# A change to a kernel

A Trainium2 kernel in raw Bass. Each change is traced through the code before it is run; then its result is given, and at the end why.

## The inputs

From the reference program:

~~~python
kernel_name = 'mk_early_fusion_embed_d1_tok_img768_r4_867a82'
~~~

The reference program's inputs, by name, type and shape:

~~~text
x: float32 [32, 3, 96, 96]
x_txt: int32 [32, 128]
L0_tok_stem_w: float32 [96, 3, 4, 4]
L0_tok_stem_b: float32 [96]
L0_tok_bn1_g: float32 [96]
L0_tok_bn1_b: float32 [96]
L0_tok_bn1_m: float32 [96]
L0_tok_bn1_v: float32 [96]
L0_tok_off_w: float32 [32, 96, 4, 4]
L0_tok_off_b: float32 [32]
L0_tok_dcn_w: float32 [192, 96, 4, 4]
L0_tok_dcn_b: float32 [192]
L0_tok_bn2_g: float32 [192]
L0_tok_bn2_b: float32 [192]
L0_tok_bn2_m: float32 [192]
L0_tok_bn2_v: float32 [192]
L0_txt_weight: float32 [50257, 192]
L0_attn_Wq: float32 [192, 192]
L0_attn_bq: float32 [192]
L0_attn_Wk: float32 [192, 192]
L0_attn_bk: float32 [192]
L0_attn_Wv: float32 [192, 192]
L0_attn_bv: float32 [192]
L0_attn_Wo: float32 [192, 192]
L0_attn_bo: float32 [192]
L0_ffn_w1: float32 [512, 192, 16]
L0_ffn_w2: float32 [192, 512, 16]
~~~

## The kernel

This version passes the check below. Parts that the changes do not touch are left out, as marked.

~~~python
from contextlib import ExitStack
import concourse.bass as bass
from concourse import mybir
ALU = mybir.AluOpType
ACT = mybir.ActivationFunctionType
F32 = mybir.dt.float32
F32R = mybir.dt.float32r
BF16 = mybir.dt.bfloat16
I32 = mybir.dt.int32
AX_X = mybir.AxisListType.X
P = 128
B = 32
D = 192
# ... lines 14 to 20 left out
VIS = HO * HO
TXT = 128
TOK = VIS + TXT
ROWS = TOK // 2
# ... lines 25 to 28 left out
PAIRS = B // 2
# ... lines 30 to 33 left out
RING = 4
# ... lines 35 to 39 left out
HEADS, DH = 12, 16
HG = HEADS // 4
HID = 512
# ... lines 43 to 46 left out
MAGIC = 12582912.0
# ... lines 48 to 53 left out
    def __init__(self, engine, sem, base=0):
        self.engine, self.sem, self.base, self.n = engine, sem, base, 0
# ... lines 56 to 63 left out
def memories(nc, stack):
    def sb(name, shape, dt=F32):
        return stack.enter_context(nc.sbuf_tensor(name, shape, dt))
    def ps(name, shape):
        return stack.enter_context(nc.psum_tensor(name, shape, F32))
    def sem(name):
        return stack.enter_context(nc.semaphore(name))
    return sb, ps, sem
def share(nc, stack, *groups):
    found = []
    for g, group in enumerate(groups):
        with ExitStack() as own:
            keep = stack if g == len(groups) - 1 else own
            found.append([keep.enter_context(nc.sbuf_tensor(name, shape, dt)) for name, shape, dt in group])
    return found
# ... lines 79 to 81 left out
        sb, ps, sem = memories(nc, stack)
# ... lines 83 to 86 left out
        self.high = [sb(f"attend_{k}_high", [P, 2, n], F32R) for k, n in sizes]
        self.low = [sb(f"attend_{k}_low", [P, 2, n], F32R) for k, n in sizes]
# ... lines 89 to 96 left out
        sb = memories(nc, stack)[0]
# ... lines 98 to 115 left out
class Text:
# ... lines 117 to 120 left out
    def __init__(self, nc, stack, txt_scr, table, room):
        sb, ps, sem = memories(nc, stack)
# ... lines 123 to 127 left out
        self.spare = room[:, (B + 2 * self.GROUP) * D:]
        self.amax, self.scale, self.rec = (sb(f"text_{k}", [P, self.GROUP]) for k in ("amax", "scale", "rec"))
        self.idx_in, self.emb_in = sem("text_index_in"), [sem(f"text_in{c}") for c in range(self.CHUNKS)]
        self.step, self.ready = sem("text_step"), sem("text_ready")
        self.out = [sem(f"text_out{u}") for u in range(2)]
    def form(self, nc, dve, c):
# ... lines 134 to 150 left out
        nc.vector.tensor_tensor(q, e, q, ALU.add).then_inc(self.ready, 1)
    def gather(self, pool, b):
        pool.indirect_dma_start(self.emb[:, b, :], None, self.table,
                                bass.IndirectOffsetOnAxis(self.idx[:, b:b + 1], 0)).then_inc(self.emb_in[b // self.GROUP], 16)
    def store(self, engine, c):
        engine.wait_ge(self.ready, c + 1)
# ... lines 157 to 172 left out
def stem_phase(nc, c, patches, stem_w, vec_in, ident_in, inv, shift, hT_all, by_pixel, room, pixel_out, pix_scr, text, txt_idx):
    UP = P // 2
    K1 = PATCH + 1
    with ExitStack() as stack:
        sb, ps, sem = memories(nc, stack)
# ... lines 178 to 192 left out
        patch_in = [sem(f"patch_in{u}") for u in range(RING)]
# ... lines 194 to 198 left out
        def _(sp):
# ... lines 200 to 217 left out
            def turn(t, u):
                sp.wait_ge(pix_done, 2 * (RING * t + u) + 2)
                load(RING * t + u + RING, u)
                results_out(RING * t + u, u)
            for p in range(PAIRS - RING):
                turn(p // RING, p % RING)
                for dst, src, done in c.loads[p:p + 1] if p < c.FIRST else ():
                    sp.dma_start(dst, src).then_inc(done, 16)
# ... lines 226 to 228 left out
        def _(pool):
# ... lines 230 to 240 left out
        def _(dve):
# ... lines 242 to 246 left out
            for i in range(2):
                nc.vector.tensor_scalar(w_rows[0:C1, i, 0:PATCH], w_rows[0:C1, i, 0:PATCH], inv[0:C1, 0:1], None,
                                        ALU.mult).then_inc(w_scaled, 1)
# ... lines 250 to 253 left out
            def pair(t, u):
                p = RING * t + u
                for i in range(2):
                    dve.wait_ge(chan_read, 2 * p + i + 1)
                    y = hT_all[0:C1, bass.ds((2 * p + i) * PIX, PIX)]
                    nc.vector.scalar_tensor_tensor(y, y, SLOPE, y, ALU.mult, ALU.max).then_inc(chan_ready, 1)
                for i in range(2):
                    dve.wait_ge(pix_read, 2 * p + i + 1)
                    y = by_pixel[u][0:PIXC, i, :]
                    nc.vector.scalar_tensor_tensor(y, y, SLOPE, y, ALU.mult, ALU.max).then_inc(pix_ready, 1)
# ... lines 264 to 267 left out
        def _(pe):
# ... lines 269 to 300 left out
        def _(act):
            def pair(t, u, first=False):
                p = RING * t + u
                for i in range(2):
                    act.wait_ge(chan_done, 2 * p + i + 1)
                    y = hT_all[0:C1, bass.ds((2 * p + i) * PIX, PIX)].rearrange("p (h n) -> p h n", h=2)
                    nc.scalar.activation(y, chan[0:C1, i, :, 0:PIX // 2], ACT.Copy).then_inc(chan_read, 1)
                for i in range(2):
# ... lines 309 to 311 left out
                    nc.scalar.activation(by_pixel[u][0:PIXC, i, :], pix[0:PIXC, i, 0:NPIXC * C1],
                                         ACT.Copy).then_inc(pix_read, 1)
# ... lines 314 to 318 left out
def offset_phase(nc, c, inv, shift, hT_all, pixel_out, room, pos_scr, text, chunks):
# ... lines 320 to 322 left out
    with ExitStack() as stack:
        sb, ps, sem = memories(nc, stack)
# ... lines 325 to 331 left out
        w_high, attend_ready = sem("attend_w_high"), sem("attend_consts")
# ... lines 333 to 338 left out
        def _(sp):
# ... lines 340 to 345 left out
            for u in range(RING):
                sp.wait_ge(pixel_out[u], 32 * (PAIRS // RING))
            sp.wait_ge(pos_out, 16 * NG)
        @block.scalar
        def _(act):
            for dst, src, done in c.loads[c.FIRST:]:
                act.dma_start(dst, src).then_inc(done, 16)
            act.wait_ge(c.attend_in, c.attend_count)
            for raw, high, low in zip(c.raw, c.high, c.low):
                nc.scalar.activation(high[:], raw[:, 0:2, :], ACT.Copy).then_inc(w_high, 1)
                nc.scalar.activation(low[:, 1, :], raw[:, 2, :], ACT.Copy).then_inc(w_high, 1)
        @block.gpsimd
        def _(pool):
# ... lines 359 to 364 left out
        def _(pe):
# ... lines 366 to 380 left out
        def _(dve):
            dve.wait_ge(c.offset_in, 64)
            for j in range(4):
                of = (inv, shift)[j // 2]
                nc.vector.tensor_scalar(diag[0:C1, j, :], c.ident[0:C1, 0:C1], of[0:C1, j % 2 + 1:j % 2 + 2], None,
                                        ALU.mult).then_inc(diag_ready, 1)
# ... lines 387 to 394 left out
            for n, (raw, high, low) in enumerate(zip(c.raw, c.high, c.low)):
                dve.wait_ge(w_high, 2 * n + 2)
                nc.vector.tensor_tensor(low[:, 0, :], raw[:, 0, :], high[:, 0, :].bitcast(F32),
                                        ALU.subtract).then_inc(attend_ready, 1)
                nc.vector.scalar_tensor_tensor(low[:, 1, :], low[:, 1, :].bitcast(F32), c.rest_low[:, 0:1], raw[:, 2, :],
                                               ALU.mult, ALU.add).then_inc(attend_ready, 1)
# ... lines 401 to 407 left out
def sample_phase(nc, c, front, spare, pos_scr, pix_scr, samp_all, text, chunks):
    S2 = SAMPLES // 2
    with ExitStack() as stack:
        sb, ps, sem = memories(nc, stack)
# ... lines 412 to 428 left out
        def _(sp):
# ... lines 430 to 441 left out
        def _(pool):
# ... lines 443 to 454 left out
        def _(dve):
            def weigh(t, u, first):
# ... lines 457 to 462 left out
                nc.vector.tensor_tensor(wt[0:PIXC, u], dy[u][0:PIXC],
                                        hx[u][0:PIXC, :].rearrange("p (a n) -> p a n", a=1)
                                        .to_broadcast([PIXC, NPIXC, SAMPLES]), ALU.mult).then_inc(weights, 1)
# ... lines 466 to 473 left out
        def _(act):
# ... lines 475 to 485 left out
            def store(t, u):
                act.wait_ge(product, 2 * t + u + 1)
                nc.scalar.activation(
                    samp_all[0:C1, :, bass.ds((2 * t + u) * VIS, VIS)],
                    acc[0:C1, u, :, 0:S2].rearrange("p h (k n) -> p h k n", n=VIS), ACT.Copy).then_inc(stored, 1)
# ... lines 491 to 499 left out
        def _(pe):
# ... lines 501 to 517 left out
def deform_phase(nc, c, w, samp_all, vis_scr, text, chunks):
    with ExitStack() as stack:
        sb, ps, sem = memories(nc, stack)
# ... lines 521 to 523 left out
        step = sem("deform_step")
# ... lines 525 to 528 left out
        def _(sp):
# ... lines 530 to 538 left out
        def _(pe):
            pe.wait_ge(c.dcn_in, 16)
            for t in range(VT):
                if t >= 4:
                    pe.wait_ge(step, 3 * (t - 4) + 1)
# ... lines 544 to 548 left out
        def _(dve):
# ... lines 550 to 566 left out
        last = s.mark(nc.vector.bn_aggr(mv[0:ROWS, n, :], stats[0:ROWS, n, :]))
# ... lines 568 to 577 left out
        last = nc.vector.tensor_scalar(xn[0:ROWS, n, 0:D], x[0:ROWS, n, :], mv[0:ROWS, n, 0:1],
                                       rstd[0:ROWS, n:n + 1], ALU.subtract, ALU.mult)
# ... lines 580 to 584 left out
class SplineFront:
    S1 = 6
    ROOM = 4 * 4 * HID
    def __init__(self, nc, stack):
        sb, ps, sem = memories(nc, stack)
# ... lines 590 to 605 left out
        self.outer_ready, self.inner_ready, self.v_ready = (sem(f"spline_{k}") for k in ("outer", "inner", "v_ready"))
        self.high_ready, self.low_ready = sem("spline_high_ready"), sem("spline_low_ready")
# ... lines 608 to 628 left out
    def norm_out(self, nc, dve, t, first=False):
# ... lines 630 to 633 left out
    def turn(self, nc, pe, xT, t, first=False):
# ... lines 635 to 648 left out
    def round_in(self, nc, n, src):
        nc.scalar.activation(n, src, ACT.Copy, bias=MAGIC).then_inc(self.n_ready, 1)
    def folds(self, nc, act, g, src, t):
        nc.scalar.activation(t, src, ACT.Abs, bias=self.fold[:, 0:1], scale=4.0).then_inc(self.fold_ready, 1)
        act.wait_ge(self.fold_ready, 2 * g + 1)
        nc.scalar.activation(t, t, ACT.Abs, bias=self.fold[:, 1:2]).then_inc(self.fold_ready, 1)
        act.wait_ge(self.fold_ready, 2 * g + 2)
        nc.scalar.activation(t, t, ACT.Abs, bias=self.fold[:, 2:3]).then_inc(self.t_ready, 1)
# ... lines 657 to 663 left out
    def high1(self, nc, act, g, a, b):
        act.wait_ge(self.v_ready, g + 1)
        nc.scalar.activation(a.bitcast(F32R), b, ACT.Copy).then_inc(self.high_ready, 1)
    def outer(self, nc, dve, g, a, t):
        dve.wait_ge(self.a2_ready, g + 1)
        nc.vector.scalar_tensor_tensor(a, t, 2.0, a, ALU.subtract, ALU.mult).then_inc(self.outer_ready, 1)
    def inner(self, nc, dve, g, b, t):
        dve.wait_ge(self.b2_ready, g + 1)
        nc.vector.scalar_tensor_tensor(b, t, 1.0, b, ALU.subtract, ALU.mult).then_inc(self.inner_ready, 1)
    def value(self, nc, dve, g, a, b):
        dve.wait_ge(self.outer_ready, g + 1)
        dve.wait_ge(self.inner_ready, g + 1)
        nc.vector.tensor_tensor(b, b, a, ALU.subtract).then_inc(self.v_ready, 1)
    def low1(self, nc, dve, g, t, a, b):
        dve.wait_ge(self.high_ready, g + 1)
        nc.vector.tensor_tensor(t.bitcast(F32R), b, a, ALU.subtract).then_inc(self.low_ready, 1)
def attend_phase(nc, c, front, a, vis_scr, txt_scr, h_scr, w_raw, w1_in, total_scr, rec_scr):
# ... lines 681 to 685 left out
    SUMS, PART = 48, HEADS * TOK // 48
    with ExitStack() as stack:
        sb, ps, sem = memories(nc, stack)
# ... lines 689 to 698 left out
        xh, xl, xr = (sb(f"attend_x_{k}", [P, PT], F32R) for k in ("high", "low", "rest"))
# ... lines 700 to 751 left out
        def load(engine, dst, done, t):
            b = bass.ds(2 * t, 2)
            rest = ROWS - VIS
            even, odd = dst[:, 0:4:2, :], dst[:, 1:4:2, :]
            engine.dma_start(even[0:VIS], vis[:, b, :]).then_inc(done, 16)
            engine.dma_start(even[VIS:ROWS], txt[0:rest, b, :]).then_inc(done, 16)
            engine.dma_start(odd[0:ROWS], txt[rest:TXT, b, :]).then_inc(done, 16)
        def leave(engine, t, u):
            engine.wait_ge(h_ready, 2 * t + 2)
            engine.dma_start(h_scr[bass.ds(t * PT, PT), :].rearrange("(n p) d -> p n d", p=ROWS),
                             h2[u][0:ROWS]).then_inc(h_out[u], 16)
        @block.sync
        def _(sp):
# ... lines 765 to 767 left out
            sp.dma_start(w_raw[:], a["w1"].rearrange("p i (h r) o -> p (i h) (r o)", h=2)).then_inc(w1_in, 16)
# ... lines 769 to 808 left out
        def _(pool):
# ... lines 810 to 829 left out
        def _(dve):
# ... lines 831 to 850 left out
            def low(at, count, dst, high, factor):
                bank, c = at
                cols = dst.shape[-1]
# ... lines 854 to 856 left out
            def low_x(t, i, at):
                bank, c = at
                dve.wait_ge(x_high, 3 * t + (1, 3)[i])
                dst, high = ((xl, xh), (xr, xr))[i]
                rows, to = ((slice(0, D0), slice(0, D0)), (slice(0, D1), slice(D1, P)))[i]
                nc.vector.tensor_tensor(dst[to, :], xb[rows, bank, 0:PT], high[rows, :].bitcast(F32),
                                        ALU.subtract).then_inc(emptied[bank], 1)
# ... lines 864 to 872 left out
            def weigh(t, i):
                dve.wait_ge(spread_in[i], 64 * t + 64)
                nc.vector.tensor_tensor(oT[i][:].rearrange("p g n -> p (g n)"), mixed[i][:], spread[i][:],
                                        ALU.mult).then_inc(weighed, 1)
# ... lines 877 to 964 left out
        def _(act):
            def turned(i, at):
# ... lines 967 to 969 left out
                for dst in ((xh,), (xr, xe))[i]:
                    nc.scalar.activation(dst[0:rows, :], xb[0:rows, bank, 0:PT], ACT.Copy).then_inc(x_high, 1)
            def high(dst, at):
                bank, c = at
                act.wait_ge(filled[bank], c + 1)
                nc.scalar.activation(dst, xb[:, bank, 0:dst.shape[-1]], ACT.Copy).then_inc(split, 1)
            def values(u, i, at):
                bank, c = at
                act.wait_ge(filled[bank], c + 1)
                nc.scalar.activation(va[u][0:ROWS, 2 * i:2 * i + 2, :, 0:DH],
                                     xb[0:ROWS, bank, 0:2 * D].rearrange("p (n h d) -> p n h d", n=2, d=DH),
                                     ACT.Copy).then_inc(emptied[bank], 1)
            def mix_out(a, i, at, first):
# ... lines 983 to 986 left out
                nc.scalar.activation(mixed[i][:], xb[:, bank, 0:SC], ACT.Copy).then_inc(emptied[bank], 1)
# ... lines 988 to 1063 left out
        def _(pe):
# ... lines 1065 to 1085 left out
            def project(high, low, g, at):
# ... lines 1087 to 1092 left out
                nc.tensor.matmul(y, low[0:D1 + 2, 1, c], xe[0:D1 + 2, :], start=False,
                                 stop=True).then_inc(filled[bank], 1)
            def values(i, at):
                bank = claim(at)
                for n in range(2):
                    cols = slice((2 * i + n) * ROWS, (2 * i + n + 1) * ROWS)
                    y = xb[0:ROWS, bank, n * D:(n + 1) * D]
                    nc.tensor.matmul(y, xh[:, cols], wvh[:, 0, :], start=True, stop=False)
                    nc.tensor.matmul(y, xh[:, cols], wvl[:, 0, :], start=False, stop=False)
                    nc.tensor.matmul(y, xl[:, cols], wvh[:, 0, :], start=False, stop=False)
                    nc.tensor.matmul(y, xr[:, cols], wvh[:, 1, :], start=False, stop=False)
                    last = nc.tensor.matmul(y, xe[0:D1 + 2, cols], wvl[0:D1 + 2, 1, :], start=False, stop=True)
                last.then_inc(filled[bank], 1)
            def queries_scores(a, u, i, q, first=False):
# ... lines 1107 to 1109 left out
                for g in range(HG):
                    for k in (k1[u], k2[u]):
                        for j in range(2):
                            r = slice(64 * h + 32 * j, 64 * h + 32 * j + 32)
                            nc.tensor.matmul(sc[0:ROWS, j, g * SPAN:(g + 1) * SPAN],
                                             q1[u][r, g, i * TOK + n * ROWS:i * TOK + (n + 1) * ROWS],
                                             k[r, g, i * TOK + FROM[n]:i * TOK + FROM[n] + SPAN],
                                             start=(g == 0 and k is k1[u]), stop=False)
                add_mask(sc, n, [(2 * h + j, j) for j in range(2)], True).then_inc(by_query, 1)
            def add_mask(scores, n, tiles, stop):
                for p in range(3):
                    for row, bank in tiles:
                        r = slice(32 * row, 32 * row + 32)
# ... lines 1123 to 1127 left out
                        else:
                            rows, groups = of.ap[0], of.ap[1]
                            to = bass.AP(tensor=of.tensor, offset=of.offset,
# ... lines 1131 to 1137 left out
            def keys_scores(a, u, i, c, most, first=False):
                if not (first and c == 0):
                    pe.wait_ge(exped, 2 * a + c)
                for g in range(HG):
                    for k in (k1[u], k2[u]):
                        for j in range(4):
                            r = slice(32 * j, 32 * j + 32)
                            nc.tensor.matmul(tp[0:ROWS, j, g * SPAN:(g + 1) * SPAN],
                                             k[r, g, i * TOK + c * ROWS:i * TOK + (c + 1) * ROWS],
                                             q1[u][r, g, i * TOK + FROM[c]:i * TOK + FROM[c] + SPAN],
                                             start=(g == 0 and k is k1[u]), stop=False)
# ... lines 1149 to 1151 left out
                for g in range(HG):
                    for j in range(4):
                        r = slice(32 * j, 32 * j + 32)
# ... lines 1155 to 1166 left out
            def mix(a, u, i, c, at):
                bank = claim(at) if c == 0 else at[0]
                pe.wait_ge(exped, 2 * a + c + 1)
                for g in range(HG):
                    for j in range(4):
                        n = slice(0, TOK) if c == 0 else slice(FROM[c], TOK)
# ... lines 1173 to 1269 left out
                for u in range(2):
                    pair(tt, u)
            pair(PAIRS // 2 - 1, 0)
            pair(PAIRS // 2 - 1, 1, more=False)
# ... lines 1274 to 1280 stand in the diff
    HALVES = 8
    RING = 4
    HALF = S1 // 2
    HC = HALF * PT
# ... lines 1285 to 1308 stand in the diff
        hid = [sb(f"spline1_hid{m}", [P, PT]) for m in range(MC)]
# ... lines 1310 to 1323 stand in the diff
        f_ready, f_used = sem("spline_f_ready"), sem("spline_f_used")
        summed, emptied = sem("spline1_summed"), sem("spline1_emptied")
        hid_out = [sem(f"spline1_hid_out{m}") for m in range(MC)]
        x2_in = [sem(f"spline2_x_in{u}") for u in range(2)]
        h_in = [sem(f"spline2_h_in{u}") for u in range(2)]
        h_added, y_ready = sem("spline2_h_added"), sem("spline2_y_ready")
# ... lines 1330 to 1332 left out
        def _(sp):
            def reload(t):
                sp.wait_ge(xn_ready, t)
                front.load(sp, h_scr, t)
            def leave(t):
                for m in range(MC):
                    sp.wait_ge(emptied, MC * t + m + 1)
                    sp.dma_start(hid_scr[:, m, bass.ds(t * PT, PT)], hid[m][:]).then_inc(hid_out[m], 16)
            def load_x(q, u):
# ... lines 1342 to 1351 stand in the diff
            for m in range(MC):
                sp.wait_ge(hid_out[m], 16)
            for u in range(2):
                load_x(u, u)
            sp.wait_ge(xn_ready, PAIRS)
# ... lines 1357 to 1365 stand in the diff
            def move_h(q, u, more=True):
                sp.wait_ge(y_ready, q + 1)
                sp.dma_start(out[bass.ds(q * P, P), :], y[u]).then_inc(y_out[u], 16)
                if more:
# ... lines 1370 to 1373 left out
            leave(PAIRS - 1)
# ... lines 1375 to 1377 left out
            with sp.Fori(1, OT // 2 - 1) as tt:
# ... lines 1379 to 1390 left out
        def _(pool):
            with pool.Fori(2, PAIRS) as t:
# ... lines 1393 to 1395 left out
        def _(dve):
            def weight_low(j):
                dve.wait_ge(w_high_ready, j + 1)
                nc.vector.tensor_tensor(w_low[:, j, :], w_raw[:, j, :], w_high[:, j, :].bitcast(F32),
# ... lines 1400 to 1406 stand in the diff
                cols = slice(half * HC, (half + 1) * HC)
                if j == 0:
                    dve.wait_ge(low_ready, k + 1)
                if not (first and j < RING):
                    dve.wait_ge(f_used, HALVES * k + j - RING + 1)
                for part, v in enumerate((a_[u], t_[u])):
# ... lines 1413 to 1432 stand in the diff
                        if more2:
                            front.norm_out(nc, dve, k + 2)
# ... lines 1435 to 1467 stand in the diff
                    leave(tt - 1 if u == 0 else tt, q - 1, v, early)
            def leave(tt, q, u, early):
                dve.wait_ge(f_used, L1U * PAIRS + 4 * q + 4)
# ... lines 1471 to 1486 stand in the diff
            tile2(0, 1, early=True)
            tile2(1, 0, early=True)
            tile2(1, 1)
            with dve.Fori(2, OT // 2) as tt:
# ... lines 1491 to 1493 left out
            leave(OT // 2, OT - 1, 0, False)
        @block.scalar
        def _(act):
            def weight_high(j):
                act.wait_ge(w1_in, 16)
                nc.scalar.activation(w_high[:, j, :], w_raw[:, j, :], ACT.Copy).then_inc(w_high_ready, 1)
            def basis1(k, u, first=False):
                act.wait_ge(xT_ready, k + 1)
                if not first:
                    act.wait_ge(f_ready, L1F * (k - 1))
                n, t, a, b = (y[u][:, 0:C1_] for y in (n_, t_, a_, b_))
                front.positions(nc, act, xT, t, k)
                front.round_in(nc, n, t)
                front.folds(nc, act, k, t, t)
                front.square_outer(nc, act, k, a, t)
                front.square_inner(nc, act, k, b, t)
            def high1(k, u):
                front.high1(nc, act, k, a_[u][:, 0:C1_], b_[u][:, 0:C1_])
            def position(tt, q, u, dst):
                act.wait_ge(x2_in[u], 16 * tt + 16)
                for r in range(4):
                    nc.scalar.activation(dst[:, r * HID:(r + 1) * HID].rearrange("p (c n) -> p c n", c=CH), x2[u],
                                         ACT.Identity, bias=bias2[:, r:r + 1], scale=SPL_SCALE).then_inc(s_ready, 1)
                act.wait_ge(s_ready, S1 * PAIRS + 4 * q + 4)
            def before2(tt, q, u):
# ... lines 1519 to 1537 stand in the diff
                        act.wait_ge(summed, (MC - 1) * t + m + 1)
                    else:
                        act.wait_ge(f_used, HALVES * t + HALVES)
                    if not first:
                        act.wait_ge(hid_out[m], 16 * t)
                    nc.scalar.activation(hid[m][:], acc[:, m, 0:PT], ACT.Copy, scale=1.0 / 6.0).then_inc(emptied, 1)
            for j in range(HALVES):
# ... lines 1545 to 1547 left out
            def tile1(tt, u, first=False):
                k = 2 * tt + u
                empty(k - 2, first)
                basis1(k, u)
                high1(k, u)
            tile1(1, 0, True)
            tile1(1, 1)
            with act.Fori(2, PAIRS // 2) as tt:
                for u in range(2):
                    tile1(tt, u)
            empty(PAIRS - 2)
            act.wait_ge(f_ready, L1F * (PAIRS - 1))
            position(0, 0, 0, t_[0])
            front.round_in(nc, n_[0][:], t_[0][:])
            front.folds(nc, act, PAIRS, t_[0][:], t_[0][:])
            front.square_outer(nc, act, PAIRS, a_[0][:], t_[0][:])
# ... lines 1564 to 1573 stand in the diff
            empty(PAIRS - 1)
            weight2_high(3)
            high2(1, 1)
            def tile2(tt, u):
                q = 2 * tt + u
# ... lines 1579 to 1582 left out
            with act.Fori(1, OT // 2 - 1) as tt:
# ... lines 1584 to 1589 left out
        def _(pe):
            def layer1(k, first=False, more=True):
                for j in range(HALVES):
                    if first:
                        pe.wait_ge(w_low_ready, j + 1)
                    pe.wait_ge(f_ready, L1F * k + 2 * j + 2)
                    for m in range(MC):
                        if j == 0 and not first:
                            pe.wait_ge(emptied, MC * (k - 1) + m + 1)
                        for r in range(HALF):
                            start, stop = j == 0 and r == 0, j == HALVES - 1 and r == HALF - 1
                            at = r * HID + m * P
                            high, low = w_high[:, j, at:at + P], w_low[:, j, at:at + P]
                            x_high, x_low = (f[j % RING][:, part * HC + r * PT:part * HC + (r + 1) * PT]
                                              for part in range(2))
                            z = acc[:, m, 0:PT]
                            nc.tensor.matmul(z, high, x_high, start=start, stop=False)
                            nc.tensor.matmul(z, high, x_low, start=False, stop=False)
                            last = nc.tensor.matmul(z, low, x_high, start=False, stop=stop)
                        if j == HALVES - 1 and m < MC - 1:
                            last.then_inc(summed, 1)
                    last.then_inc(f_used, 1)
                    if j == (6 if first else 4) and more:
                        front.turn(nc, pe, xT, k + 2)
            def layer2(q, u, first=False):
                z = acc2[:, u, 0:D]
                for i in range(4):
# ... lines 1617 to 1636 stand in the diff
            layer1(0, True)
            with pe.Fori(1, PAIRS - 2) as k:
                layer1(k)
            layer1(PAIRS - 2, more=False)
            layer1(PAIRS - 1, more=False)
            for u in range(2):
                layer2(u, u, True)
            with pe.Fori(1, OT // 2) as tt:
# ... lines 1645 to 1647 left out
def program(nc, a, out):
    def scratch(name, *shape):
        return nc.dram_tensor(name, shape, F32, kind="Internal").ap()
    txt_scr = scratch("txt_scr", B * TXT, D)
    pos_scr = scratch("pos_scr", B, 2 * SAMPLES)
    pix_scr = scratch("pix_scr", B, PIXC, NPIXC * C1)
# ... lines 1654 to 1659 stand in the diff
        front = SplineFront(nc, stack)
        with ExitStack() as early:
            w_raw = memories(nc, early)[0]("spline1_weights_raw", [P, 8, 3 * HID])
            c = Constants(nc, early, a, front)
            flat = w_raw[:].rearrange("p a n -> p (a n)")
            w_dcn = flat[:, 0:TAPS * D].rearrange("p (k d) -> p k d", d=D)
            text = Text(nc, early, txt_scr, a["table"], flat[:, TAPS * D:])
            c.more = ((w_dcn[0:C1], a["dcn_w"], c.dcn_in),)
# ... lines 1668 to 1674 stand in the diff
        sb = memories(nc, outer)[0]
        inv, shift = sb("norm_scale", [P, 3]), sb("norm_shift", [P, 3])
        with ExitStack() as stack:
            c.stage(nc, stack, a)
# ... lines 1679 to 1681 left out
            by_pixel = [room[:, u * n:(u + 1) * n].rearrange("p (i n) -> p i n", i=2) for u in range(RING)]
            pixel_out = [sem(f"stem_pixel_out{u}") for u in range(RING)]
            stem_phase(nc, c, a["patches"], a["stem_w"], a["norm_vec"], a["identity"], inv, shift, hT_all,
                       by_pixel, room[:, RING * n:], pixel_out, pix_scr, text, a["txt_idx"])
            offset_phase(nc, c, inv, shift, hT_all, pixel_out, room[:, RING * (n + PADPIX):], pos_scr, text, (0,))
        with ExitStack() as stack:
            sb, ps, sem = memories(nc, stack)
            samp_all = sb("samples", [P, TAPS, B * VIS])
            sample_phase(nc, c, front, text.spare, pos_scr, pix_scr, samp_all, text, (1,))
            deform_phase(nc, c, w_dcn, samp_all, vis_scr, text, range(2, text.CHUNKS))
def layouts(i):
# ... lines 1693 to 1725 left out
    w1 = np.asarray(i["L0_ffn_w1"]).reshape(HID, D, 4, 4).transpose(1, 2, 3, 0)
    w1t = np.empty((P, 4, 6, HID), f32)
    w1t[:, :, 0:4] = w1[0:D0]
    w1t[0:D1, :, 4:6], w1t[D1:P, :, 4:6] = w1[D0:D, :, 0:2], w1[D0:D, :, 2:4]
    w2t = np.asarray(i["L0_ffn_w2"]).reshape(D, HID // P, P, 4, 4).transpose(2, 3, 4, 1, 0).reshape(P, 4, 16, D)
# ... lines 1731 to 1736 left out
    return {
        "w1": w1t,
        "w2": w2t,
# ... lines 1740 to 1773 left out
~~~

## The check

Each version is built for the chip and then run in the instruction-level simulator with its race detector on. The run must end, and the outputs must be finite and agree with the reference within bounds. A version can fail by a data race, a semaphore race, a deadlock, NaN or inf, wrong values, a read of memory that it has not written, or a refusal by the build. The simulator fills memory that was never written with NaN and refuses most reads of bytes that still belong to an earlier tile.

## Change 1, to the kernel above

~~~diff
--- before.py
+++ after.py
@@ -1274,7 +1274,7 @@
             for i in range(2):
                 project_out(2 * PAIRS - 2 + i, i, use(PAIRS, Y[i]))
                 keep_going(28, tp[:, 0, 0:HG * P])
-def spline_phase(nc, front, a, h_scr, hid_scr, out, w_raw, w1_in):
+def spline_phase(nc, front, a, h_scr, hid_scr, step_scr, out, w_raw, w1_in):
     S1 = 6
     W2X = 2 * D0
     MC = HID // P
@@ -1285,24 +1285,29 @@
     C1_ = S1 * PT
     CH = HID // P
     C2_ = 4 * HID
-    SPLIT = HID
-    L1F, L1U = 2 * HALVES, HALVES
+    SETS = 4
+    SPLIT = SETS * P
+    L1F, L1U, L2F = 2 * HALVES, HALVES, 9
+    PART = 384
+    HIGH_AT = HALVES * HALF * HID - 4 * SETS * D
     with ExitStack() as stack:
         sb, ps, sem = memories(nc, stack)
-        layer1_low = [("spline1_weights_low", [P, HALVES, HALF * HID], F32R)]
-        layer2_spare = ([(f"spline2_f_low{i}", [P, SPLIT], F32R) for i in range(RING)] +
-                        [(f"spline2_v_{k}{u}", [P, SPLIT], F32R) for k in ("high", "low") for u in range(2)] +
-                        [("spline2_s", [P, C2_], F32)] +
-                        [("spline2_weights_split", [P, 4, CH, 2, D], F32R)])
-        (w_low,), spare = share(nc, stack, layer1_low, layer2_spare)
-        f_low, v_high, v_low, s_ = spare[0:4], spare[4:6], spare[6:8], spare[8]
-        w2_split = spare[9]
-        (w2,), (w_high,) = share(nc, stack, [("spline2_weights", [P, 4, 4 * CH, D], F32)],
-                                 [("spline1_weights_high", [P, HALVES, HALF * HID], F32R)])
+        layer1_weights = [(f"spline1_weights_{k}", [P, HALVES, HALF * HID], F32R) for k in ("low", "high")]
+        raw_weights = [("spline2_under", [P, HALVES * HALF * HID], F32), ("spline2_weights_raw", [P, 4, SETS * D], F32)]
+        layer2_room = [(f"spline2_v_{k}{u}", [P, SPLIT], F32R) for k in ("high", "low") for u in range(2)] + [
+            ("spline2_s", [P, C2_], F32), ("spline2_f_low1", [P, SPLIT], F32R),
+            ("spline2_gap", [P, HIGH_AT - 5 * SPLIT - C2_], F32),
+            ("spline2_weights_split", [P, 2, 4, SETS * D], F32R), ("spline2_weights", [P, 4, 4 * CH - SETS, D], F32)]
+        (w_low, w_high), (_, w2_raw), spare = share(nc, stack, layer1_weights, raw_weights, layer2_room)
+        v_high, v_low, s_ = [y[:] for y in spare[0:2]], [y[:] for y in spare[2:4]], spare[4][:]
+        w2_split, w2 = spare[7:9]
         f, f2 = share(nc, stack, [(f"spline1_f{i}", [P, C2_], F32R) for i in range(RING)],
                       [(f"spline2_f_high{i}", [P, SPLIT], F32R) if n == 0 else
-                       (f"spline2_f{i}", [P, C2_ - SPLIT], F32) for i in range(RING) for n in range(2)])
-        f_high, f_rest = f2[0::2], f2[1::2]
+                       (f"spline2_f{i}", [P, C2_ - SPLIT], F32) for i in range(1, 4) for n in range(2)] +
+                      [(f"spline2_f_low{i}", [P, SPLIT], F32R) for i in range(2, 4)])
+        f_high, f_rest = (None, *f2[0:6:2]), (None, *f2[1:6:2])
+        f_low = (None, spare[5], *f2[6:8])
+        step_to, step_from = sb("spline2_step_to", [P, PART]), sb("spline2_step_from", [P, PART])
         n_, t_, a_, b_ = ([of, sb(f"spline_{k}1", [P, C2_])] for k, of in
                           (("n", front.n), ("t", front.t), ("a", front.a), ("b", front.b)))
         bias2, x, xn = front.bias2, front.x, front.xn
@@ -1310,14 +1315,19 @@
         acc = ps("spline1_acc", [P, MC, 512])
         xT = ps("spline1_xT", [P, 2, 512])
         acc2 = ps("spline2_acc", [P, 2, 512])
-        S_FREE, W2_LOW_FREE = HALVES * (PAIRS - 1) + 4, HALVES * PAIRS
+        S_FREE = HALVES * (PAIRS - 1) + 4
+        HIGH_FREE = [HALVES * (PAIRS - 1) - (-(HIGH_AT + (i + 1) * SETS * D) // (HALF * HID)) for i in range(4)]
+        RAW_FREE = [HALVES * (PAIRS - 1) - (-(i + 1) * SETS * D // (HALF * HID)) for i in range(4)]
+        REST_FREE = [HALVES * (PAIRS - 1) - (-(4 * SETS * D + (i + 1) * (4 * CH - SETS) * D) // (HALF * HID)) for i in range(4)]
+        w2_flat, step_flat = a["w2"].rearrange("p i r o -> p (i r o)"), step_scr.rearrange("p i r o -> p (i r o)")
         x2 = [xn[:].rearrange("p n d -> p (n d)")[:, u * HID:(u + 1) * HID].rearrange("p (c n) -> p c n", c=CH)
               for u in range(2)]
         h = [x[:, u, :] for u in range(2)]
         y = [x[:, 2 + u, :] for u in range(2)]
         w_high_ready, w_low_ready = sem("spline1_w_high"), sem("spline1_w_low")
-        w2_in = [sem(f"spline2_w_in{i}") for i in range(4)]
+        w2_in, w2_raw_in = ([sem(f"spline2_w_{k}{i}") for i in range(4)] for k in ("in", "raw_in"))
         w2_high_ready, w2_ready = sem("spline2_w_high"), sem("spline2_w_ready")
+        step_in, step_ready, step_out = (sem(f"spline2_step_{k}") for k in ("in", "ready", "out"))
         xn_ready, twice, xT_ready = front.xn_ready, front.twice, front.xT_ready
         s_ready, n_ready, v_ready = front.s_ready, front.n_ready, front.v_ready
         high_ready, low_ready = front.high_ready, front.low_ready
@@ -1342,10 +1352,28 @@
                 sp.dma_start(x2[u], hid_scr[:, :, bass.ds(q * P, P)]).then_inc(x2_in[u], 16)
             def load_h(q, u):
                 sp.dma_start(h[u], h_scr[bass.ds(q * P, P), :]).then_inc(h_in[u], 16)
+            def load_step(k):
+                sp.dma_start(step_to[:], w2_flat[:, bass.ds(k * PART + 16 * D, PART)]).then_inc(step_in, 16)
+                sp.dma_start(step_from[:], w2_flat[:, bass.ds(k * PART, PART)]).then_inc(step_in, 16)
+            def leave_step(k):
+                sp.wait_ge(step_ready, k + 1)
+                sp.dma_start(step_flat[:, bass.ds(k * PART, PART)], step_to[:]).then_inc(step_out, 16)
+                sp.wait_ge(step_out, 16 * k + 16)
             reload(2)
-            with sp.Fori(0, PAIRS - 3) as t:
+            load_step(0)
+            reload(3)
+            leave(0)
+            with sp.Fori(1, PAIRS - 4) as t:
                 reload(t + 3)
+                for n in range(2):
+                    leave_step(2 * t - 2 + n)
+                    load_step(2 * t - 1 + n)
                 leave(t)
+            reload(PAIRS - 1)
+            leave_step(22)
+            load_step(23)
+            leave_step(23)
+            leave(PAIRS - 4)
             leave(PAIRS - 3)
             sp.wait_ge(xT_ready, PAIRS)
             sp.wait_ge(twice, PAIRS)
@@ -1357,9 +1385,13 @@
             for u in range(2):
                 load_h(u, u)
             leave(PAIRS - 2)
+            w2_from = [a["w2"][:, 0]] + [step_scr[:, i] for i in range(3)]
             for i in range(4):
-                sp.wait_ge(f_used, HALVES * (PAIRS - 1) + 2 * i + 2)
-                sp.dma_start(w2[:, i], a["w2"][:, i]).then_inc(w2_in[i], 16)
+                sp.wait_ge(f_used, RAW_FREE[i])
+                sp.dma_start(w2_raw[:, i], w2_from[i][:, 0:SETS].rearrange("p r o -> p (r o)")).then_inc(w2_raw_in[i], 16)
+            for i in range(4):
+                sp.wait_ge(f_used, REST_FREE[i])
+                sp.dma_start(w2[:, i], w2_from[i][:, SETS:4 * CH]).then_inc(w2_in[i], 16)
             def move_x(q, u):
                 sp.wait_ge(s_ready, S1 * PAIRS + 4 * q + 4)
                 load_x(q + 2, u)
@@ -1400,7 +1432,7 @@
                                         ALU.subtract).then_inc(w_low_ready, 1)
             def low2(q, u):
                 dve.wait_ge(high_ready, PAIRS + q + 1)
-                nc.vector.tensor_tensor(v_low[u][:], b_[u][:, 0:SPLIT], v_high[u][:].bitcast(F32),
+                nc.vector.tensor_tensor(v_low[u], b_[u][:, 0:SPLIT], v_high[u].bitcast(F32),
                                         ALU.subtract).then_inc(low_ready, 1)
             def take1(k, u, j, first):
                 i, half = divmod(j, 2)
@@ -1413,20 +1445,28 @@
                     nc.vector.scalar_tensor_tensor(f[j % RING][:, part * HC:(part + 1) * HC], n_[u][:, cols], MAGIC + i,
                                                    v[:, cols], ALU.is_equal, ALU.mult).then_inc(f_ready, 1)
             def take2(q, u, i):
-                if i == 0:
-                    dve.wait_ge(low_ready, PAIRS + q + 1)
-                dve.wait_ge(f_used, L1U * PAIRS + 4 * q + i - RING + 1)
-                for dst, n, v in ((f_high[i], n_[u][:, 0:SPLIT], v_high[u][:].bitcast(F32)),
-                                  (f_low[i], n_[u][:, 0:SPLIT], v_low[u][:].bitcast(F32)),
+                dve.wait_ge(f_used, L1U * PAIRS + (4 * q + i - 3 if not (isinstance(q, int) and q == 0) else 0))
+                for dst, n, v in ((f_high[i], n_[u][:, 0:SPLIT], v_high[u].bitcast(F32)),
+                                  (f_low[i], n_[u][:, 0:SPLIT], v_low[u].bitcast(F32)),
                                   (f_rest[i], n_[u][:, SPLIT:C2_], b_[u][:, SPLIT:C2_])):
-                    nc.vector.scalar_tensor_tensor(dst[:], n, MAGIC + i, v, ALU.is_equal, ALU.mult).then_inc(f_ready, 1)
-            def tile1(tt, u, first=False, more=True, more2=True):
+                    nc.vector.scalar_tensor_tensor(dst[:], n, MAGIC + i, v, ALU.is_ge, ALU.mult).then_inc(f_ready, 1)
+            def minus_value(q, u):
+                dve.wait_ge(front.outer_ready, PAIRS + q + 1)
+                dve.wait_ge(front.inner_ready, PAIRS + q + 1)
+                nc.vector.scalar_tensor_tensor(b_[u][:], a_[u][:], 0.0, b_[u][:], ALU.min,
+                                               ALU.subtract).then_inc(v_ready, 1)
+            def step(k):
+                dve.wait_ge(step_in, 32 * k + 32)
+                nc.vector.tensor_tensor(step_to[:], step_to[:], step_from[:], ALU.subtract).then_inc(step_ready, 1)
+            def tile1(tt, u, first=False, more=True, more2=True, steps=False):
                 k, v = 2 * tt + u, 1 - u
                 cols = C1_ if more else C2_
                 for j in range(HALVES):
                     take1(k, u, j, first)
                     if first:
                         weight_low(j)
+                    if steps and j in (0, 3):
+                        step(2 * (k - 2) + j // 3)
                     if more2 and j == 4:
                         front.norm_in(nc, dve, k + 2)
                     if j == 5:
@@ -1435,33 +1475,35 @@
                         front.outer(nc, dve, k + 1, a_[v][:, 0:cols], t_[v][:, 0:cols])
                     if j == 6:
                         front.inner(nc, dve, k + 1, b_[v][:, 0:cols], t_[v][:, 0:cols])
-                        front.value(nc, dve, k + 1, a_[v][:, 0:cols], b_[v][:, 0:cols])
+                        if more:
+                            front.value(nc, dve, k + 1, a_[v][:, 0:cols], b_[v][:, 0:cols])
+                        else:
+                            minus_value(0, 0)
                 if more:
                     front.low1(nc, dve, k + 1, t_[v][:, 0:C1_], a_[v][:, 0:C1_], b_[v][:, 0:C1_])
                 else:
                     low2(0, 0)
             def weight2_low(i):
                 dve.wait_ge(w2_high_ready, i + 1)
-                nc.vector.tensor_tensor(w2_split[:, i, :, 1, :], w2[:, i, 0:CH, :], w2_split[:, i, :, 0, :].bitcast(F32),
+                nc.vector.tensor_tensor(w2_split[:, 1, i], w2_raw[:, i], w2_split[:, 0, i].bitcast(F32),
                                         ALU.subtract).then_inc(w2_ready, 1)
             def tile2(tt, u, first=False, more=True, early=False):
                 q, v = 2 * tt + u, 1 - u
-                take2(q, u, 0)
+                if first:
+                    weight2_low(0)
+                    weight2_low(1)
+                take2(q, u, 1)
                 if more:
                     front.outer(nc, dve, PAIRS + q + 1, a_[v][:], t_[v][:])
-                take2(q, u, 1)
+                if first:
+                    weight2_low(2)
+                take2(q, u, 2)
                 if more:
                     front.inner(nc, dve, PAIRS + q + 1, b_[v][:], t_[v][:])
-                take2(q, u, 2)
-                if more:
-                    front.value(nc, dve, PAIRS + q + 1, a_[v][:], b_[v][:])
+                    minus_value(q + 1, v)
                 if first:
-                    dve.wait_ge(f_used, W2_LOW_FREE)
-                    weight2_low(0)
+                    weight2_low(3)
                 take2(q, u, 3)
-                if first:
-                    for i in range(1, 4):
-                        weight2_low(i)
                 if more:
                     low2(q + 1, v)
                 if not first:
@@ -1471,16 +1513,16 @@
                 dve.wait_ge(h_in[u], 16 * tt + 16)
                 if not early:
                     dve.wait_ge(y_out[u], 16 * tt)
-                nc.vector.scalar_tensor_tensor(h[u], acc2[:, u, D:2 * D], 1.0 / 6.0, h[u], ALU.mult,
+                nc.vector.scalar_tensor_tensor(h[u], acc2[:, u, D:2 * D], -1.0 / 6.0, h[u], ALU.mult,
                                                ALU.add).then_inc(h_added, 1)
                 dve.wait_ge(h_added, q + 1)
-                nc.vector.scalar_tensor_tensor(y[u], acc2[:, u, 0:D], 1.0 / 6.0, h[u], ALU.mult,
+                nc.vector.scalar_tensor_tensor(y[u], acc2[:, u, 0:D], -1.0 / 6.0, h[u], ALU.mult,
                                                ALU.add).then_inc(y_ready, 1)
             tile1(0, 0, True)
             tile1(0, 1)
             with dve.Fori(1, PAIRS // 2 - 1) as tt:
                 for u in range(2):
-                    tile1(tt, u)
+                    tile1(tt, u, steps=True)
             tile1(PAIRS // 2 - 1, 0, more2=False)
             tile1(PAIRS // 2 - 1, 1, more=False, more2=False)
             tile2(0, 0, True)
@@ -1519,19 +1561,21 @@
                 act.wait_ge(n_ready, PAIRS + q)
                 position(tt, q, u, s_)
                 act.wait_ge(v_ready, PAIRS + q - 1)
-                front.folds(nc, act, PAIRS + q, s_[:], t_[u][:])
+                front.folds(nc, act, PAIRS + q, s_, t_[u][:])
                 front.square_outer(nc, act, PAIRS + q, a_[u][:], t_[u][:])
             def after2(q, u):
-                act.wait_ge(f_ready, L1F * PAIRS + 12 * (q - 1))
-                front.round_in(nc, n_[u][:], s_[:])
+                act.wait_ge(f_ready, L1F * PAIRS + L2F * (q - 1))
+                front.round_in(nc, n_[u][:], s_)
+                if not (isinstance(q, int) and q < 2):
+                    act.wait_ge(f_used, L1U * PAIRS + 4 * q - 7)
                 front.square_inner(nc, act, PAIRS + q, b_[u][:], t_[u][:])
             def high2(q, u):
                 act.wait_ge(v_ready, PAIRS + q + 1)
-                nc.scalar.activation(v_high[u][:], b_[u][:, 0:SPLIT], ACT.Copy).then_inc(high_ready, 1)
+                nc.scalar.activation(v_high[u], b_[u][:, 0:SPLIT], ACT.Copy).then_inc(high_ready, 1)
             def weight2_high(i):
-                act.wait_ge(w2_in[i], 16)
-                act.wait_ge(f_used, HALVES * (PAIRS - 1) + 5 + i)
-                nc.scalar.activation(w2_split[:, i, :, 0, :], w2[:, i, 0:CH, :], ACT.Copy).then_inc(w2_high_ready, 1)
+                act.wait_ge(w2_raw_in[i], 16)
+                act.wait_ge(f_used, HIGH_FREE[i])
+                nc.scalar.activation(w2_split[:, 0, i], w2_raw[:, i], ACT.Copy).then_inc(w2_high_ready, 1)
             def empty(t, first=False):
                 for m in range(MC):
                     if m < MC - 1:
@@ -1564,10 +1608,10 @@
             front.square_inner(nc, act, PAIRS, b_[0][:], t_[0][:])
             act.wait_ge(f_used, S_FREE)
             high2(0, 0)
+            weight2_high(0)
+            weight2_high(1)
             act.wait_ge(f_ready, L1F * PAIRS)
             before2(0, 1, 1)
-            weight2_high(0)
-            weight2_high(1)
             after2(1, 1)
             weight2_high(2)
             before2(1, 2, 0)
@@ -1617,20 +1661,24 @@
                     if first and u == 0:
                         pe.wait_ge(w2_in[i], 16)
                         pe.wait_ge(w2_ready, i + 1)
-                    pe.wait_ge(f_ready, L1F * PAIRS + 12 * q + 3 * i + 3)
-                    if i == 0 and not first:
-                        pe.wait_ge(y_ready, q - 1)
+                    if i == 0:
+                        pe.wait_ge(low_ready, PAIRS + q + 1)
+                        if not first:
+                            pe.wait_ge(y_ready, q - 1)
+                        high, low, rest = v_high[u], v_low[u], b_[u][:, SPLIT:C2_]
+                    else:
+                        pe.wait_ge(f_ready, L1F * PAIRS + L2F * q + 3 * i)
+                        high, low, rest = f_high[i], f_low[i], f_rest[i]
                     for r in range(4 * CH):
-                        cols = slice(r * P, (r + 1) * P)
                         start, stop = i == 0 and r == 0, i == 3 and r == 4 * CH - 1
-                        if r < CH:
-                            nc.tensor.matmul(acc2[:, u, 0:2 * D], f_high[i][:, cols],
-                                             w2_split[:, i, r].rearrange("p s o -> p (s o)"), start=start, stop=False)
-                            last = nc.tensor.matmul(z, f_low[i][:, cols], w2_split[:, i, r, 0, :],
-                                                    start=False, stop=False)
+                        if r < SETS:
+                            cols = slice(r * P, (r + 1) * P)
+                            both = w2_split[:, :, i, r * D:(r + 1) * D]
+                            nc.tensor.matmul(acc2[:, u, 0:2 * D], high[:, cols], both, start=start, stop=False)
+                            last = nc.tensor.matmul(z, low[:, cols], both[:, 0], start=False, stop=False)
                         else:
-                            cols = slice((r - CH) * P, (r - CH + 1) * P)
-                            last = nc.tensor.matmul(z, f_rest[i][:, cols], w2[:, i, r, :],
+                            cols = slice((r - SETS) * P, (r - SETS + 1) * P)
+                            last = nc.tensor.matmul(z, rest[:, cols], w2[:, i, r - SETS, :],
                                                     start=False, stop=stop)
                     last.then_inc(f_used, 1)
             front.turn(nc, pe, xT, 1)
@@ -1654,6 +1702,7 @@
     vis_scr = scratch("vis_scr", B * VIS, D)
     h_scr = scratch("h_scr", ALL, D)
     hid_scr = scratch("hid_scr", P, HID // P, ALL)
+    step_scr = scratch("step_scr", P, 3, 16, D)
     with ExitStack() as stack:
         sb, ps, sem = memories(nc, stack)
         w1_in = sem("spline1_w_in")
@@ -1668,7 +1717,7 @@
             tokens(nc, c, text, w_dcn, a, front, pos_scr, pix_scr, vis_scr)
             attend_phase(nc, c, front, a, vis_scr, txt_scr, h_scr, w_raw, w1_in, scratch("total_scr", 2, 4, HG * TOK),
                          scratch("rec_scr", 2, 4, HG * TOK))
-        spline_phase(nc, front, a, h_scr, hid_scr, out.rearrange("b n d -> (b n) d"), w_raw, w1_in)
+        spline_phase(nc, front, a, h_scr, hid_scr, step_scr, out.rearrange("b n d -> (b n) d"), w_raw, w1_in)
 def tokens(nc, c, text, w_dcn, a, front, pos_scr, pix_scr, vis_scr):
     room = front.room
     with ExitStack() as outer:
~~~

### Trace

1. The hunks, in order.
- The signature gains `step_scr`.
- New constants are SETS 4, L2F 9, PART 384 and HIGH_AT; SPLIT, now SETS * P, stays 512.
- The weights share one room, the `f`/`f2` room is recut, and `step_to`, `step_from` are new.
- New wait counts are HIGH_FREE, RAW_FREE and REST_FREE. New semaphores are `w2_raw_in` and `step_in/ready/out`.
- SP gains `load_step`/`leave_step` and split weight loads.
- DVE: `take2` drops i = 0, uses `is_ge` and loses the `low_ready` wait; `minus_value`, `step` and the `tile2` order are new; `leave` has negative factors.
- ACT: thresholds move in `after2` and `weight2_high`.
- PE: i = 0 reads `v_high`, `v_low` and `b_` directly.
- `step_scr` is a DRAM scratch of [P,3,16,D].

2. Algebra. A sum over equal bins becomes w0·v + Σ[n ≥ i](w_i − w_{i−1})·v. PE uses `w2_from` = w2[:,0], then the steps. `load_step` takes flat k·384 + 3072 minus flat k·384, and 16·192 = 3072 is one i-plane. 3·3072 = 9216 = 24·384, so k runs 0..23. `minus_value` gives min(a,0) − b, and `leave` multiplies by −1/6, so the sign cancels. With b = inner and a = outer this is −(b − min(a,0)), a clipped form of the old b − a. The range of a (a cubic with t − 2) is built in lines left out or unchanged; nothing printed contradicts the form.

3. Step counts. SP issues load 0. In the loop over t = 1..11 (PAIRS = 32//2 = 16, bound 12) it leaves 2t−2, 2t−1 and loads 2t−1, 2t. That leaves 0..21 and loads 1..22; the tail leaves 22, loads 23, leaves 23. DVE steps 2(k−2) and 2(k−2)+1 for k = 2..13, that is 0..23. The counts agree. `leave_step` waits `step_out` at 16k+16 before `step_to` is reloaded, and `step_from` is reloaded only after `step_ready`. Both are closed by those waits.

4. Weight room, in elements per partition. Layer 1: low 0..12288, high 12288..24576. Raw: under 0..12288, raw 12288..15360. Layer 2: four v tiles to 2048, s to 4096, f_low1 to 4608, a gap of 9216 − 2560 − 2048 = 4608 to 9216, split 9216..15360, w2 15360..24576. The total is 24576 on both sides. The low half of split lies exactly over `w2_raw`, so `weight2_low(i)` is an in-place subtract of the same range. RAW_FREE[0] = 120 + ceil division: −(−768//1536) = 1, giving 121. This frees slice j = 0 of the last layer 1 tile, the right slice of `w_high`. HIGH_FREE[0] uses (9216+768)/1536 = 6.5, rounded to 7, hence 127. Those cover the bytes.

5. The `f` room. `share` enters all groups but the last in `own`, which is closed, and only the last group stays on `stack`. Group one: four tiles of C2_ = 2048, so 0..8192. Before the change, group two was 4·(512+1536) = 8192, equal to it. Now it is 3·(512+1536) + 2·512 = 7168. Does anything claim the missing 1024 elements? Nothing pads the group; the first share has a `spline2_gap`, this one has none. The next allocation is `step_to, step_from = sb(...)`.

6. The design needs `f2` to land on the released bytes of `f`, so the allocator hands released space out again. `step_to` then starts at 7168 and ends at 7552, and `step_from` takes 7552..7936. Tile f[3] is 6144..8192, so these are its columns 1024..1408 and 1408..1792. Are those columns used? `take1` writes f[j % 4][part·HC : (part+1)·HC], with HC = 3·PT. A tile of PT tokens is loaded as four blocks of ROWS, so PT = 2·TOK = 2·(128+VIS), and 2·HC = 6·PT is at least 1536. Columns 1024..1536 are in use whatever VIS is.

7. Is the overlap ordered in time? SP runs `reload(2)`, which waits `xn_ready` at 2, and then `load_step(0)`, which writes `step_to` and `step_from`. DVE in `tile1(0,0,True)` writes f[3] at j = 3 and j = 7, and PE reads `x_high`/`x_low` from f[3] for the same j. DVE first waits on `step_in` in `step(0)` at k = 2. No wait in `load_step` names `f_ready` or `f_used`. So the DMA write and the DVE write of f[3], and the PE read of it, are unordered. In the steady loop each tile has two DMA loads, a DVE in-place subtract in `step_to`, and a DMA reading `step_to` while f[3] is rewritten. `leave(t)` waits `emptied`, which orders some earlier reads, but the loads for later tiles still fall beside j = 3 and j = 7. This does not close.

8. `n_[1]` then starts at 7936, f[3] column 1792. Whether 6·PT passes that depends on VIS, whose HO is in a left-out line; the finding does not need it.

9. `take2` and `low_ready`. In `tile2(0,0,True)` the last DVE instruction is `low2(1,1)`, writing `v_low[1]`. The next is `take2(1,1,1)`, waiting only `f_used` ≥ 128 + 4 + 1 − 3 = 130, which is PE finishing i = 1 of q = 0. The f_low instruction reads `v_low[1]` without a wait on its producer. The Trainium skill's VectorE page says the drain does not make a same-engine read after write safe, though one intervening DVE op removed the staleness when measured. Here the f_high op intervenes, so the value may be right, while a detector going by semaphores can still object. Later tiles have `leave` with its `h_added` wait between. This is a second, weaker suspicion of the same kind.

10. PE, i = 0: `low_ready` at PAIRS+q+1 covers v_low and, through `high_ready` and `v_ready`, v_high and b. Rewriting b for q is held by `f_used` ≥ 128 + 4q − 7 in `after2`, which is layer2(q−2) having finished i = 0. For q = 2 that is 129. This closes. `both` is [P,2,192] with a step of 3072 elements and N = 384, inside one bank, a legal later-dim step.

11. Deadlock: `w2` loads wait on REST_FREE up to 128, and layer 1 on PE does not wait on `w2_in`. ACT's `weight2_high(0)` waits `f_used` 127, reachable by layer 1 alone once its f tiles are ready. No cycle appears in the printed lines.

12. Weighing: the overlap of `step_to`/`step_from` with live columns of f[3] follows from sizes and is met first, as early as `load_step(0)` beside the first layer 1 tile. Wrong values would follow from it too, but the race detector should report the unordered accesses before outputs are compared. The missing `low_ready` wait ranks second and points the same way. The forecast is a data race.

Verdict before the run: it fails with a data race (chance of passing: 6 in 100).

### Result

The version failed with a data race.

~~~text
RaceCondition: Single-core race (core 0)
WRITE(spline1_f3) without proper synchronization with prior op WRITE(spline2_step_to) that updates spline2_step_in to 16, but this WRITE only waited on spline2_step_in >= 0. The prior op is SDMA packets on HWDGE queue of SP (qSPDynamicHW) engines 0,1,2,3,4,5,6,7,8,9,10,11,12,13,14,15 (#366 on engine 0).
Prior Instruction I-11560 :  SP DMACopy out=[dt.float32@spline2_step_to_set:[[384, 128], [1, 384]]] in=[dt.float32@w2_set+3072:[[12288, 128], [1, 384]]] queue=qSPDynamicHW mode=Copy oob_is_err=True cce_op=AluOpType.bypass single_packet=False ant_dge_precooked=True  update:S[spline2_step_in]+=16
Current Instruction I-11870 : DVE TensorScalarPtr out=[dt.float32r@spline1_f3_set+984:[[2048, 128], [1, 984]]] in=[dt.float32@spline_front_set+984:[[8192, 128], [1, 984]], 12582913, dt.float32@spline_front_set+3032:[[8192, 128], [1, 984]]] op0=AluOpType.is_equal reverse0=False op1=AluOpType.mult reverse1=False apply_transpose=False is_tensor_scalar_addr=False is_scalar_tensor_tensor=True is_tensor_tensor_scan=False negate_second_output=False  update:S[spline_f_ready]++1
~~~

## Trying a fix

Steps 5 to 7 found this: prior `spline2_step_to` (I-11560, SP) meets `spline1_f3` (I-11870, DVE, columns 984 to 1968), waiting `spline2_step_in` >= 0. The larger group must be kept; 2·HC = 1968 columns suffice. Step 9's lost `low_ready` wait is another missing order, restored at i = 1.

~~~diff
--- before.py
+++ after.py
@@ -1302,8 +1302,9 @@
         v_high, v_low, s_ = [y[:] for y in spare[0:2]], [y[:] for y in spare[2:4]], spare[4][:]
         w2_split, w2 = spare[7:9]
-        f, f2 = share(nc, stack, [(f"spline1_f{i}", [P, C2_], F32R) for i in range(RING)],
+        f2, f = share(nc, stack,
                       [(f"spline2_f_high{i}", [P, SPLIT], F32R) if n == 0 else
                        (f"spline2_f{i}", [P, C2_ - SPLIT], F32) for i in range(1, 4) for n in range(2)] +
-                      [(f"spline2_f_low{i}", [P, SPLIT], F32R) for i in range(2, 4)])
+                      [(f"spline2_f_low{i}", [P, SPLIT], F32R) for i in range(2, 4)],
+                      [(f"spline1_f{i}", [P, 2 * HC], F32R) for i in range(RING)])
         f_high, f_rest = (None, *f2[0:6:2]), (None, *f2[1:6:2])
         f_low = (None, spare[5], *f2[6:8])
@@ -1446,4 +1447,6 @@
                                                    v[:, cols], ALU.is_equal, ALU.mult).then_inc(f_ready, 1)
             def take2(q, u, i):
+                if i == 1:
+                    dve.wait_ge(low_ready, PAIRS + q + 1)
                 dve.wait_ge(f_used, L1U * PAIRS + (4 * q + i - 3 if not (isinstance(q, int) and q == 0) else 0))
                 for dst, n, v in ((f_high[i], n_[u][:, 0:SPLIT], v_high[u].bitcast(F32)),
~~~

The kept group now holds 4·1968 = 7872 elements against 7168, so the step tiles lie past both. Layer 2 writes its `f2` tiles only after `f_used` 128, so shifted boundaries inside the room are harmless. The room grows by 704 elements, and the space left is not printed; a refusal by the build is the main risk. The `low_ready` count is reached by earlier DVE work and cannot block. The clipped value remains a small risk. Chance of passing: 80 in 100.

The patched version passed the check.

The patched version passed and was not run on a chip. The kept 7872 elements cure the overlap, at the cost of 704 more elements of room, and no part of the change is given up. "The larger group must be kept" is false: a gap tile ending the kept `f2` group would serve too. The 1968-column tiles and the `low_ready` wait were not tested alone, so neither is proven needed.

## Why change 1 failed

The rule comes from the code: `share` keeps only its last group allocated, so that group has to be as long as every group that is live beside a later allocation. Before the change both `f` groups took 8192 elements per partition and no step buffers existed, so whatever was allocated next lay past both.

A chip would be harmed (not run): the Trainium skill's architecture page says that the engines synchronize only through semaphores. Here two live buffers shared bytes with no semaphore between the DMA write and the DVE write, so weight steps or layer 1 operands could be overwritten.

The trace in hindsight. Step 5 decided it, with the 7168 against 8192 count; steps 6 and 7 placed the overlap and showed that no wait orders it. Step 7 undercounts the steady loop: each tile there has two `load_step` calls, which are four DMA loads, two DVE subtracts and two stores, because `step` runs at j = 0 and j = 3. Its conclusion does not depend on that count. Step 6 rests on an inference about the allocator, which the message supports. Step 2 leaves the range of a to unprinted lines.

Step 8's doubt is settled: 6·PT = 2·984 = 1968, which passes column 1792, so `n_[1]` overlapped f[3] too, by 176 columns. Step 9's doubt, `take2(1,1,1)` reading `v_low[1]` without a wait on its producer, is not settled. The patched version adds `dve.wait_ge(low_ready, PAIRS + q + 1)` at i = 1, but no run isolates it, and the intervening f_high instruction leaves its effect on a chip unclear.

To carry over. When a change recuts buffers that reuse released space and allocates new ones straight after, compare the per-partition totals of the old and new groups, and check whether the next allocation falls on bytes still live in the earlier phase.
